# A change to a kernel

A Trainium2 kernel in raw Bass. Each change is traced through the code before it is run; then its result is given, and at the end why.

## The kernel

This version passes the check below. Parts that the changes do not touch are left out, as marked.

~~~python
from contextlib import ExitStack
import numpy as np
import concourse.bass as bass
from concourse import mybir
ALU = mybir.AluOpType
ACT = mybir.ActivationFunctionType
AX = mybir.AxisListType
F32 = mybir.dt.float32
BF16 = mybir.dt.bfloat16
I32 = mybir.dt.int32
U32 = mybir.dt.uint32
U8 = mybir.dt.uint8
P = 128
# ... lines 14 to 19 left out
RING = 4
BANK = 512
# ... lines 22 to 27 left out
def decoder_layer(nc, x, ctxT, ctx_mask, norm1_w, norm2_w, in_wT, in_b, conv_w, conv_b, xp_wT, dt_wT, dt_b,
# ... lines 29 to 31 left out
    DI = out_wT.shape[0]
    NS = A_log.shape[2]
# ... lines 34 to 41 left out
    KD = D // P
    KI = DI // P
    HALF = T // 2
    JT = HALF // P
# ... lines 46 to 73 left out
    with ExitStack() as ctx:
        def sb(name, shape, dt=F32):
            return ctx.enter_context(nc.sbuf_tensor(name, shape, dt))
        def sem(name):
            return ctx.enter_context(nc.semaphore(name))
        psA = ctx.enter_context(nc.psum_tensor("psA", [P, RING, BANK], F32))
# ... lines 80 to 85 left out
        ident = sb("ident", [P, P])
# ... lines 87 to 127 left out
        diag_d = sb("diag_d", [P, KI, P])
# ... lines 129 to 146 left out
        yT = yT_flat.rearrange("p (t d) -> p t d", d=DI)
        zeros = yT_flat[:, 0:4 * D]
        xnT = by_half(carve(2 * KD * HALF))
        xm = by_ring(carve(KI * HALF))
        xd = carve(HALF)
# ... lines 152 to 164 left out
        h_ring = by_ring(carve(8 * HALF))
# ... lines 166 to 239 left out
        bg_full = sem("bg_full")
        bg_by_act, bg_by_dve = sem("bg_by_act"), sem("bg_by_dve")
        opened = sem("opened")
# ... lines 243 to 259 left out
        small_found = sem("small_found")
        slope_ready = sem("slope_ready")
        cubic_step = sem("cubic_step")
        series_step = sem("series_step")
        gate_ready = sem("gate_ready")
        replaced = sem("replaced")
        dt_ready = sem("dt_ready")
        dtu_ready = sem("dtu_ready")
        b_by_act = sem("b_by_act")
        b_by_pool = sem("b_by_pool")
        da_ready = sem("da_ready")
        dbu_full = sem("dbu_full")
        scanned = sem("scanned")
        c_stored = sem("c_stored")
        c_loaded = [sem(f"c_loaded{q}") for q in range(4)]
        carried = sem("carried")
        c_weighed = sem("c_weighed")
        summed = sem("summed")
        y_kept = sem("y_kept")
        diag_ready = sem("diag_ready")
        xb_ready = sem("xb_ready")
        sum01 = sem("sum01")
        base_ready = sem("base_ready")
        ln_stats = sem("ln_stats")
        ln_done = sem("ln_done")
        blocks_ready = sem("blocks_ready")
        score_max = sem("score_max")
        expo = sem("expo")
        sum_inv = sem("sum_inv")
        route_step = sem("route_step")
        gap_exp = sem("gap_exp")
        routed = sem("routed")
        steps_ready = sem("steps_ready")
        xs_zeroed = sem("xs_zeroed")
        xs_sorted = sem("xs_sorted")
        xs_loaded = sem("xs_loaded")
        w_ready = [sem("w_ready0"), sem("w_ready1")]
        tileT_full = sem("tileT_full")
        tileT_ready = sem("tileT_ready")
        hid_full = sem("hid_full")
        hid_ready = sem("hid_ready")
        gelu_ready = sem("gelu_ready")
        turn_full = sem("turn_full")
        hidT_ready = sem("hidT_ready")
        y_full = sem("y_full")
        y_ready = sem("y_ready")
        y_stored = sem("y_stored")
        picked_in = [sem(f"picked_in{q}") for q in range(B)]
        x2_stored = sem("x2_stored")
        x2_first = sem("x2_first")
        x2_middle = sem("x2_middle")
        eps_ready = sem("eps_ready")
        expert_ready = sem("expert_ready")
        fin_step = sem("fin_step")
        fin_root = sem("fin_root")
        stored = sem("stored")
        waits_passed = sem("waits_passed")
        CONSTS = 10
        CHUNKS = NS * KI
        ITEMS = 8
        GROUPS = B // 2
        RUN = ITEMS * CHUNKS
        TAIL = 64
# ... lines 323 to 334 stand in the diff
        CUBIC = [33, 35, 43, 44]
# ... lines 336 to 345 stand in the diff
        for g0 in range(GROUPS):
            for slot_at in range(-1, ITEMS + 1):
                for r in range(CHUNKS):
                    for name, times, shift, by, later in STAGES:
                        if r in times and 0 <= slot_at + shift < ITEMS:
                            now = (g0 * (ITEMS + 2) + slot_at) * CHUNKS + r
                            assert not drained_by[by] or drained_by[by][-1] <= now + later
                            assert len(bg_jobs) < 2 or bg_jobs[-2][2] <= now + 1
                            drained_by[by].append(now + later)
                            bg_at[name, g0 * ITEMS + slot_at + shift, times.index(r)] = (len(bg_jobs), len(drained_by[by]))
                            bg_jobs.append((by, len(drained_by[by]), now + later))
        def filled(name, i, j):
            return bg_at[name, i, j][0] + 1
        def taken(name, i, j):
            return bg_at[name, i, j][1]
        def bg_bank(name, i, j):
            return FILL_BANKS + bg_at[name, i, j][0] % 2
        def alone(engine):
            engine.sem_inc(waits_passed, 1)
        def chunk(c):
            q, n, f = c // CHUNKS, c % CHUNKS // KI, c % KI
            return q, n, f
        def item_at(p):
            q = p // 2
            return p % 2, q, q // 2, q % 2
        def when(c):
            s, r = divmod(c, CHUNKS)
            items = [q if 0 <= q < ITEMS else None for q in (s - 1, s, s + 1, s + 2)]
            return (r, *items)
        order_d = [("score", 0, 0), ("score", 0, 1), ("score", 1, 0), ("score", 1, 1)]
        order_a = []
        for t in range(TT + 2):
            order_d += [("score", t + 2, n) for n in range(2) if t + 2 < TT]
            order_d += [("out", t - 1, 0)] if 1 <= t <= TT else []
            order_a += [("probs", t, n) for n in range(2) if t < TT]
            order_a += [("heads", t - 2, 0)] if t >= 2 else []
        assert len(order_d) == len(order_a) == 3 * TT
        def score_job(t, n):
            return order_d.index(("score", t, n))
        def out_job(t):
            return order_d.index(("out", t, 0))
        def probs_job(t, n):
            return order_a.index(("probs", t, n))
        def heads_job(t):
            return order_a.index(("heads", t, 0))
        GAP_STEP = NT + 1
        SEL_STEP = GAP_STEP + NT + 4
        FIN_NORM = 3 * TT + 1
        FIN_PER = TT + TT + 2 * FIN_NORM + 3
        batch_order = [0, B - 1] + list(range(1, B - 1))
        turn_order = [(k, 2 * q + half) for q in batch_order for half in range(2) for k in range(KD)]
        assert CH == 2 * B and x2_out.offset == x2[:, NT - TT:NT, :].offset
        block = ctx.enter_context(nc.Block())
        loads = [
            (in_w_sb[:, :, :], in_wT.rearrange("(k p) f -> p k f", p=P)),
            (out_w_sb[:, :, :], out_wT.rearrange("(k p) f -> p k f", p=P)),
            (xp_w_sb[:, :, :], xp_wT.rearrange("(k p) f -> p k f", p=P)),
            (dt_w_sb[:, :], dt_wT),
            (write_w_sb[:, :, :], write_wT.rearrange("(k p) f -> p k f", p=P)),
            (read_w_sb[:, :, :], read_wT.rearrange("(k p) f -> p k f", p=P)),
            (wq_sb[:, :, :], Wq.rearrange("(k p) f -> p k f", p=P)),
            (wo_sb[:, :, :], Wo.rearrange("(k p) f -> p k f", p=P)),
            (norm_sb[:, 0, :], norm1_w),
# ... lines 409 to 438 left out
        def _(sp):
# ... lines 440 to 455 left out
            def store_c(i):
                sp.wait_ge(bg_by_act, taken("xd", i, 0))
                sp.dma_start(c_dram[i * NS:(i + 1) * NS, :], xd[R + NS:R + 2 * NS, :]).then_inc(c_stored, 16)
# ... lines 459 to 522 left out
        def _(pool):
            pool.memset(zeros[:, :], 0.0).then_inc(consts_ready, 1)
            pool.memset(ident[:, :], 0.0).then_inc(consts_step, 1)
# ... lines 526 to 534 left out
            pool.affine_select(out=ident[:, :], in_=ident[:, :], compare_op=ALU.not_equal, fill=1.0, base=0,
# ... lines 536 to 548 left out
            for g0 in range(GROUPS):
# ... lines 550 to 555 left out
                def normalise(i):
# ... lines 557 to 559 left out
                    else:
                        pool.wait_ge(bg_full, filled("xnT", i - 1, KD - 1))
                    if i - 3 >= i0:
                        pool.wait_ge(bg_full, filled("mo", i - 3, JT - 1))
# ... lines 564 to 573 left out
                def spread_b(v):
                    q, n = divmod(v, NS)
                    i = i0 + q
                    if n == 0:
                        pool.wait_ge(bg_by_act, taken("uT", i, KI - 1))
                        pool.wait_ge(bg_by_act, taken("bcT", i, 0))
# ... lines 580 to 583 left out
                def weigh_c(c):
                    q, n, f = chunk(c)
                    v = c // KI
                    if f == 0:
                        pool.wait_ge(c_loaded[v % C_SLOTS], 16 * (g0 * ITEMS * NS // C_SLOTS + v // C_SLOTS + 1))
                        u, layer_half, m, h = item_at(q)
                        if h == 0:
                            pool.wait_ge(scanned, g0 * RUN + c + KI)
                            first = c % H_SLOTS
                            pool.tensor_copy(carry[:, u, n, :].unsqueeze(2),
                                             h_ring[:, first:first + KI, HALF - 1:HALF]).then_inc(carried, 1)
                            pool.wait_ge(carried, (g0 * 4 + m * 2 + u) * NS + n + 1)
                    pool.wait_ge(scanned, g0 * RUN + c + 1)
                    pool.tensor_tensor(h_ring[:, c % H_SLOTS, :], h_ring[:, c % H_SLOTS, :],
                                       c_rows[:, v % C_SLOTS, :], ALU.mult).then_inc(c_weighed, 1)
                pool.wait_ge(w_loaded, LOADED)
                for c in range(-2 * CHUNKS, RUN + TAIL):
# ... lines 601 to 605 left out
                    if s is not None and s < 4 and r == XB:
                        add_bias(i0 + s)
                    if p is not None and r == NORM:
                        normalise(i0 + p)
                    if p is not None and r in CUBIC:
                        soften(i0 + p, CUBIC.index(r))
# ... lines 612 to 640 left out
                        .then_inc(y_stored, 16)
                return end
            with pool.Fori(0, E // 2 - 1) as pair:
                for r in range(2):
                    end = keep_results(pair * 2 + r)
                    pool.wait_ge(y_ready, end + 1)
                    alone(pool)
                    load_expert(pool, pair * 2 + (r + 2), r)
            for e in range(E - 2, E):
                tiles = keep_results(e)
            pool.wait_ge(y_stored, tiles * 16)
            alone(pool)
            for t in range(NT):
                for r in range(2):
                    pool.indirect_dma_start(picked[:, r, t, :], None, ys_dram, bass.IndirectOffsetOnAxis(slot[:, r, t:t + 1], 0))\
                        .then_inc(picked_in[t // TT], 16)
        @block.scalar
        def _(act):
            for dst, src in loads[1::2]:
                act.dma_start(dst, src).then_inc(w_loaded, 16)
            act.sem_inc(act_drained, RING)
            act.wait_ge(eps_ready, 2)
            act.wait_ge(w_loaded, LOADED)
            act.activation(lng[:, 1:2], lng[:, 0:1], ACT.Abs).then_inc(act_setup, 1)
            act.activation(alog_sb[:, :, :], alog_sb[:, :, :], ACT.Exp).then_inc(act_setup, 1)
            act.wait_ge(act_setup, 2)
            act.activation(lng[:, 2:3], lng[:, 1:2], ACT.Exp, scale=-1.0).then_inc(act_setup, 1)
            act.wait_ge(act_setup, 3)
            act.activation(lng[:, 3:4], lng[:, 2:3], ACT.Ln, bias=1.0).then_inc(act_setup, 1)
            act.wait_ge(dve_setup, 4)
            act.activation(strip[:, :], strip[:, :], ACT.Exp, scale=lng[:, 5:6]).then_inc(act_setup, 1)
            def drain(job, bank, dst, width=BANK, func=ACT.Copy, **kw):
                act.wait_ge(act_full, job + 1)
                act.activation(dst, psA[:, bank, 0:width], func, **kw).then_inc(act_drained, 1)
            def turned(b, stage, dst, scale=None, shift=0, halves_first=True):
                for j in range(2 * KD):
                    k, half = (j % KD, j // KD) if halves_first else (j // 2, j % 2)
                    kw = {} if scale is None else {"scale": scale[:, k:k + 1]}
                    drain(job_a(b, stage, j), bank_a(stage, j),
                          dst[:, k, shift + half * HALF:shift + (half + 1) * HALF], **kw)
            def root_of(dst, src, scale, ready, eps=0):
                act.wait_ge(*ready)
                act.activation(dst, src, ACT.Sqrt, scale=scale, bias=eps_sb[:, eps:eps + 1]).then_inc(root, 1)
            for g0 in range(GROUPS):
                i0 = g0 * ITEMS
                def bg_drain(name, i, j, dst, func=ACT.Copy, rows=P, **kw):
                    act.wait_ge(bg_full, filled(name, i, j))
                    act.activation(dst, psD[0:rows, bg_bank(name, i, j), :], func, **kw).then_inc(bg_by_act, 1)
                def square(i, j):
                    u, q, m, h = item_at(i - i0)
                    if j == 0:
                        act.wait_ge(x_loaded[u], 16 * (g0 + 1))
                        act.wait_ge(dt_ready, KI * max(i - 1, 0))
                    if m == 1:
                        act.wait_ge(bg_by_dve, taken("mo", i - 4, j))
                    act.activation(unused[:, j, :], xin[:, u, h * JT + j, :], ACT.Square, accum_out=mean_sq[:, j:j + 1])\
                       .then_inc(squares, 1)
                def log_rms(i):
                    act.wait_ge(squares, JT * (i + 1))
                    act.activation(inv_rms[:, 0, :], mean_sq[:, :], ACT.Ln, scale=1.0 / D, bias=eps_sb[:, 0:1]).then_inc(inverse, 1)
                def find_rms(i):
                    if i > 0:
# ... lines 703 to 718 stand in the diff
                                   scale=conv_w_sb[:, f, TAPS - 1:TAPS], bias=tap_bias[:, f:f + 1]).then_inc(tap0_ready, 1)
                def silu_conv(i):
                    for f in range(KI):
                        act.wait_ge(conv_step, (i * KI + f + 1) * TAPS)
                        act.activation(xm[:, f, :], xm[:, f, :], ACT.Silu).then_inc(xm_ready, 1)
                def silu_gate(i):
                    act.wait_ge(bg_by_act, taken("gate", i, KI - 1))
                    for f in range(KI):
                        act.activation(gate[:, f, :], gate[:, f, :], ACT.Silu).then_inc(gate_ready, 1)
                def decline(i, f):
                    n = i * KI + f
                    act.wait_ge(bg_full, filled("z", i, f))
                    act.activation(soft_e[:, f, :], psD[:, bg_bank("z", i, f), :], ACT.Abs, bias=dt_b_sb[:, f:f + 1])\
                       .then_inc(soft_abs, 1)
                    act.wait_ge(soft_abs, n + 1)
                    act.activation(soft_e[:, f, :], soft_e[:, f, :], ACT.Exp, scale=-1.0).then_inc(soft_exp, 1)
                def slope(i, f):
                    n = i * KI + f
                    act.wait_ge(soft_exp, n + 1)
                    if n >= 2:
                        act.wait_ge(replaced, n - 1)
                    act.activation(series[:, f % 2, :], soft_e[:, f, :], ACT.Copy, scale=1.0 / 3.0, bias=-0.5)\
                       .then_inc(slope_ready, 1)
                def logarithms(i):
                    for f in range(KI):
                        act.wait_ge(soft_exp, i * KI + f + 1)
                        if f == 0:
                            act.wait_ge(dt_ready, KI * i)
                        act.activation(soft_ln[:, f, :], soft_e[:, f, :], ACT.Ln, bias=1.0).then_inc(soft_log, 1)
                def spread_b(v, j):
                    q, n = divmod(v, NS)
                    i = i0 + q
                    if n == 0:
                        act.wait_ge(bg_by_act, taken("uT", i, KI - 1))
                    if v >= 2:
                        act.wait_ge(dbu_full, g0 * RUN + (v - 1) * KI)
                    act.activation(g[:, v % 2, j, :], uT[:, i % 2, j, :], ACT.Copy, scale=bc[:, i % 2, j, n:n + 1])\
                       .then_inc(b_by_act, 1)
                def decay(c):
                    q, n, f = chunk(c)
                    i = i0 + q
                    if c % CHUNKS == 0:
                        act.wait_ge(dt_ready, KI * (i + 1))
                    if c >= DA_SLOTS:
                        act.wait_ge(scanned, g0 * RUN + c - DA_SLOTS + 1)
                    act.activation(da_ring[:, c % DA_SLOTS, :], dt[:, i % 2, f, :], ACT.Exp,
                                   scale=negA[:, f, n:n + 1]).then_inc(da_ready, 1)
                for c in range(-2 * CHUNKS, RUN + TAIL):
                    r, k, s, p, p2 = when(c)
                    if 0 <= c + DECAY_AHEAD < RUN:
                        decay(c + DECAY_AHEAD)
# ... lines 770 to 777 stand in the diff
                        j = XNT.index(r - 1)
                        if j == 0 and p >= 2:
                            act.wait_ge(bg_full, filled("gate", i0 + p - 2, KI - 1))
                        bg_drain("xnT", i0 + p, j, xnT[:, p % 2, j, :], scale=norm_sb[:, p // 4, j:j + 1])
                    if p is not None and r - 1 in IN:
                        last_tap(i0 + p, IN.index(r - 1))
                    if s is not None and r - 1 in GATE:
                        f = GATE.index(r - 1)
                        if f == 0 and s >= 1:
                            act.wait_ge(bg_by_dve, taken("turn", i0 + s - 1, JT - 1))
                        bg_drain("gate", i0 + s, f, gate[:, f, :], ACT.Identity, bias=in_b_sb[:, KI + f:KI + f + 1])
                    if p is not None and r == SILU:
# ... lines 790 to 796 stand in the diff
                    if p is not None and r - 1 in BCT:
                        i = i0 + p
                        act.wait_ge(bg_full, filled("bcT", i, 0))
                        act.activation(bc[:, p % 2, :, :], psD[:, bg_bank("bcT", i, 0), 0:JT * 2 * NS]
                                       .rearrange("p (t c) -> p t c", t=JT), ACT.Copy).then_inc(bg_by_act, 1)
                    if p is not None and r - 1 in Z:
                        decline(i0 + p, Z.index(r - 1))
                    if p is not None:
                        for f in range(KI):
                            if r == SLOPE[f]:
                                slope(i0 + p, f)
                    if r == LOGS:
                        if p is not None:
                            logarithms(i0 + p)
                        if p2 is not None:
                            log_rms(i0 + p2)
                    if p2 is not None and r == RMS:
                        find_rms(i0 + p2)
                    if p is not None and r - 1 in UT:
                        i, f = i0 + p, UT.index(r - 1)
                        act.wait_ge(bg_full, filled("uT", i, f))
                        act.activation(uT[:, p % 2, :, f * P:(f + 1) * P], psD[:, bg_bank("uT", i, f), :]
                                       .rearrange("p (t c) -> p t c", t=JT), ACT.Copy).then_inc(bg_by_act, 1)
                for u in range(2):
                    b = g0 * 2 + u
                    turned(b, "oT", oT, shift=1)
                    for j in range(TT // 2):
                        drain(job_a(b, "v", j), bank_a("v", j), v_sb[:, 2 * j:2 * j + 2, :].rearrange("p t d -> p (t d)"))
                    turned(b, "rT", rT, halves_first=False)
                    root_of(rt[:, :], aggr[:, :, 1], 1.0, (ln_stats, b * (4 * TT) + 2 * TT), 1)
                    turned(b, "xaT", xaT)
                    turned(b, "qT", qT, halves_first=False)
                    def exps(t):
                        for n in range(2):
                            act.wait_ge(dve_drained, job_d(b, "score", score_job(t, n)) + 1 + RING)
                            act.activation(prob[:, t % 4, n, :], prob[:, t % 4, n, :], ACT.Exp).then_inc(expo, 1)
                    exps(0)
                    exps(1)
                    for t in range(TT + 2):
                        if t < TT:
                            for n in range(2):
                                j = probs_job(t, n)
                                drain(job_a(b, "probs", j), bank_a("probs", j), probT[:, t % 4, n, :])
                        if t + 2 < TT:
                            exps(t + 2)
                        if t >= 2:
                            j = heads_job(t - 2)
                            act.wait_ge(act_full, job_a(b, "probs", j) + 1)
                            act.activation(attT[:, :, (t - 2) * P:(t - 1) * P], psA[:, bank_a("probs", j), 0:KD * P]
                                           .rearrange("p (k t) -> p k t", k=KD), ACT.Copy).then_inc(act_drained, 1)
                    root_of(rt[:, :], aggr[:, :, 1], 1.0, (ln_stats, b * (4 * TT) + 4 * TT))
            for j, (k, c) in enumerate(turn_order):
                drain(END_A + j, j % RING, x2T[:, k, c * BANK:(c + 1) * BANK])
            act.wait_ge(route_step, GAP_STEP)
            act.activation(rest[:, 1, :], rest[:, 0, :], ACT.Exp).then_inc(gap_exp, 1)
            act.sem_inc(tileT_ready, 1)
            def tile_turned(i):
                act.wait_ge(tileT_full, i + 2)
                act.activation(tileT, psA[:, 0, 0:KD * P].rearrange("p (k t) -> p k t", k=KD), ACT.Copy)\
                   .then_inc(tileT_ready, 1)
            def gelu(i, d=0):
                for n in range(2):
                    act.wait_ge(turn_full, i * 2 + (2 * d + n + 1))
                    act.wait_ge(hid_ready, i * 2 + (2 * d + n + 3))
                    act.activation(act_hid[:, n * BANK:(n + 1) * BANK], hid[:, n * BANK:(n + 1) * BANK], ACT.Gelu)\
                       .then_inc(gelu_ready, 1)
            act.sem_inc(gelu_ready, 2)
            tile_turned(0)
            act.wait_ge(routed, 1)
            with act.Fori(0, E // 2) as pair:
                for r in range(2):
                    first, end = expert_tiles(act, pair * 2 + r)
                    gelu(first)
                    tile_turned(first + 1)
                    with act.Fori(first, end - 1) as i:
                        gelu(i, 1)
                        tile_turned(i + 2)
            for q in range(B):
                for r in range(2):
                    act.wait_ge(fin_step, FIN_PER * q + 2 * TT + r * (FIN_NORM + 3) + 2 * TT)
                    act.activation(frt[:, q % 2, r, :], faggr[:, q % 2, :, 1], ACT.Sqrt, bias=eps_sb[:, 0:1])\
                       .then_inc(fin_root, 1)
        @block.tensor
        def _(pe):
            def claim_a(job):
                pe.wait_ge(act_drained, job + 1)
            def claim_d(job):
                pe.wait_ge(dve_drained, job + 1)
            def turn(b, stage, src, ready=None, first=0):
                for j in range(2 * KD):
                    k, half = j % KD, j // KD
                    if ready is not None and k == 0:
                        pe.wait_ge(ready, first + (half + 1) * JT)
                    claim_a(job_a(b, stage, j))
                    for t in range(JT):
                        mm = pe.transpose(psA[:, bank_a(stage, j), t * P:(t + 1) * P],
                                          src[:, half * JT + t, k * P:(k + 1) * P], ident[:, :])
                    mm.then_inc(act_full, 1)
            def product(out_ap, pairs):
                for i, (lhs, rhs) in enumerate(pairs):
                    mm = pe.matmul(out_ap, lhs, rhs, start=i == 0, stop=i == len(pairs) - 1)
                return mm
            def token_rows(bank, ps, t0, lhs, rhs, tiles):
                for r in range(2):
                    mm = product(ps[:, bank, r * D:(r + 1) * D],
                                 [(lhs[:, k, (t0 + r) * P:(t0 + r + 1) * P], rhs[:, k, :]) for k in range(tiles)])
                return mm
            pe.wait_ge(w_loaded, LOADED)
            pe.wait_ge(consts_ready, CONSTS)
            for m in range(KD):
                claim_d(m)
                product(psD[:, m, 0:B * M].rearrange("p (b m) -> p b m", b=B),
                        [(wk_sb[:, c, m * P:(m + 1) * P], ctx_sb[:, c, :, 0:M]) for c in range(2)])\
                    .then_inc(dve_full, 1)
            for j in range(B // 2):
                claim_d(KD + j)
                for r in range(2):
                    mm = product(psD[:, KD + j, r * D:(r + 1) * D],
                                 [(ctx_sb[:, c, 2 * j + r, :], wv_sb[:, c, :]) for c in range(2)])
                mm.then_inc(dve_full, 1)
            for g0 in range(GROUPS):
                i0 = g0 * ITEMS
                def claim_bg(name, i, j):
                    q = bg_at[name, i, j][0]
                    if q >= 2:
# ... lines 922 to 928 stand in the diff
                    mm.then_inc(bg_full, 1)
                def leave(i, j):
                    claim_bg("mo", i, j)
                    pe.wait_ge(bg_by_dve, taken("turn", i, j))
                    product(psD[:, bg_bank("mo", i, j), 0:D], [(y[:, j % 2, f, :], out_w_sb[:, f, :]) for f in range(KI)])\
                        .then_inc(bg_full, 1)
                def turn_xn(i, k):
                    pe.wait_ge(normed, (i + 1) * JT)
                    claim_bg("xnT", i, k)
                    for t in range(JT):
                        mm = pe.transpose(psD[:, bg_bank("xnT", i, k), t * P:(t + 1) * P], xn[:, t, k * P:(k + 1) * P], ident[:, :])
                    mm.then_inc(bg_full, 1)
                def project_in(name, i, f, column):
                    pe.wait_ge(bg_by_act, taken("xnT", i, KD - 1))
                    claim_bg(name, i, f)
# ... lines 944 to 956 stand in the diff
                    for t in range(JT):
                        mm = pe.transpose(psD[:, bg_bank("bcT", i, 0), t * 2 * NS:(t + 1) * 2 * NS],
                                          xd[R:R + 2 * NS, t * P:(t + 1) * P], ident[R:R + 2 * NS, R:R + 2 * NS])
                    mm.then_inc(bg_full, 1)
                def project_dt(i, f):
                    claim_bg("z", i, f)
                    pe.matmul(psD[:, bg_bank("z", i, f), :], dt_w_sb[:, f * P:(f + 1) * P], xd[0:R, :],
                              start=True, stop=True).then_inc(bg_full, 1)
                def turn_u(i, f):
                    pe.wait_ge(dtu_ready, i * KI + f + 1)
                    claim_bg("uT", i, f)
                    for t in range(JT):
                        mm = pe.transpose(psD[:, bg_bank("uT", i, f), t * P:(t + 1) * P], dtu[:, f, t * P:(t + 1) * P], ident[:, :])
                    mm.then_inc(bg_full, 1)
                def fill(c):
                    if c % KI == 0:
                        pe.wait_ge(b_by_act, JS * (g0 * ITEMS * NS + c // KI + 1))
                        pe.wait_ge(b_by_pool, g0 * ITEMS * NS + c // KI + 1)
                    if c >= FILL_BANKS:
                        pe.wait_ge(scanned, g0 * RUN + c - FILL_BANKS + 1)
                    for j in range(JT):
# ... lines 978 to 998 stand in the diff
                claim_d(job_d(2 * g0, "mem", 0) + RING - 1)
                if g0 == 0:
                    pe.wait_ge(diag_ready, KI)
                for c in range(-2 * CHUNKS, RUN + TAIL):
                    r, k, s, p, p2 = when(c)
                    if 0 <= c + FILL_AHEAD < RUN:
                        fill(c + FILL_AHEAD)
                    if 0 <= c - SUM_AFTER < RUN:
                        add_y(c - SUM_AFTER)
                    if k is not None and r in TURN:
                        turn_y(i0 + k, TURN.index(r))
                    if k is not None and r in MO:
                        leave(i0 + k, MO.index(r))
                    if p is not None and r in XNT:
# ... lines 1013 to 1020 stand in the diff
                        project_dt(i0 + p, Z.index(r))
                    if p is not None and r in UT:
                        turn_u(i0 + p, UT.index(r))
                    if s is not None and r in GATE:
                        project_in("gate", i0 + s, GATE.index(r), KI + GATE.index(r))
                pe.wait_ge(bg_by_dve, taken("mo", i0 + ITEMS - 1, JT - 1))
                for u in range(2):
                    b = g0 * 2 + u
                    pe.wait_ge(o2_again, b * 16 + 16)
                    turn(b, "oT", o2)
                    pe.wait_ge(act_drained, job_a(b, "oT", 2 * KD) + RING)
                    pe.wait_ge(blocks_ready, b * 3 + 1)
                    for j in range(TT // 2):
                        claim_a(job_a(b, "v", j))
                        token_rows(bank_a("v", j), psA, 2 * j, oT[:, :, 1:T + 1], write_w_sb, KD).then_inc(act_full, 1)
                    for j, (i, half) in enumerate(MEM_S):
                        lo, hi = max(P * i, half * HALF), (half + 1) * HALF
                        claim_d(job_d(b, "mem", j))
                        product(psD[:, bank_d("mem", j), 0:hi - lo],
                                [(oT[:, k, P * i:P * i + P], oT[:, k, 1 + lo:1 + hi]) for k in range(KD)]).then_inc(dve_full, 1)
                    pe.wait_ge(act_drained, job_a(b, "v", TT // 2) + RING)
                    pe.wait_ge(dve_drained, job_d(b, "mem", len(MEM_S)) + RING)
                    for j in range(2 * KD):
                        k, half = j // 2, j % 2
                        claim_a(job_a(b, "rT", j))
                        tiles = [i for i in range(TT) if (i, half) in MEM_S]
                        for i in tiles:
                            lo, hi = max(P * i, half * HALF), (half + 1) * HALF
                            at0 = sm_first[(i, half)]
                            mm = pe.matmul(psA[:, bank_a("rT", j), lo - half * HALF:HALF], v_sb[:, i, k * P:(k + 1) * P],
                                           sm_flat[:, at0:at0 + hi - lo], start=i == 0, stop=i == tiles[-1])
                        mm.then_inc(act_full, 1)
                    pe.wait_ge(act_drained, job_a(b, "rT", 2 * KD) + RING)
                    for j in range(TT // 2):
                        claim_d(job_d(b, "rp", j))
                        token_rows(bank_d("rp", j), psD, 2 * j, rT, read_w_sb, KD).then_inc(dve_full, 1)
                    turn(b, "xaT", xa, ln_done, b * (2 * TT))
                    for j in range(2 * KD):
                        f, half = j // 2, j % 2
                        if f == 0:
                            pe.wait_ge(act_drained, job_a(b, "xaT", (half + 1) * KD) + RING)
                        claim_a(job_a(b, "qT", j))
                        product(psA[:, bank_a("qT", j), :], [(wq_sb[:, k, f * P:(f + 1) * P],
                                xaT[:, k, half * HALF:(half + 1) * HALF]) for k in range(KD)]).then_inc(act_full, 1)
                    pe.wait_ge(act_drained, job_a(b, "qT", 2 * KD) + RING)
                    pe.wait_ge(blocks_ready, b * 3 + 3)
                    def scores(t):
                        for n in range(2):
                            j = score_job(t, n)
                            claim_d(job_d(b, "score", j))
                            bank = psD[:, bank_d("score", j), :]
                            pe.matmul(bank, qT[:, n, t * P:(t + 1) * P], kblk[:, n, :, :].rearrange("p h m -> p (h m)"),
                                      start=True, stop=False)
                            pe.matmul(bank.rearrange("p (h m) -> p h m", h=8), mask_ones[:, :], mask_row[0:1, bass.ds(b, 1), :].broadcast_to([1, 8, M]),
                                      start=False, stop=True).then_inc(dve_full, 1)
                    def turn_probs(t):
                        for n in range(2):
                            j = probs_job(t, n)
                            pe.wait_ge(expo, b * (2 * TT) + (2 * t + n + 1))
                            claim_a(job_a(b, "probs", j))
                            for q in range(4):
                                mm = pe.transpose(psA[:, bank_a("probs", j), q * P:(q + 1) * P],
                                                  prob[:, t % 4, n, q * P:(q + 1) * P], ident[:, :])
# ... lines 1084 to 1093 left out
                    def turn_heads(t):
# ... lines 1095 to 1097 left out
                        for k in range(KD):
                            mm = pe.transpose(psA[:, bank_a("probs", j), k * P:(k + 1) * P],
                                              att[:, t % 2, k * P:(k + 1) * P], ident[:, :])
# ... lines 1101 to 1116 left out
            def turn_x2(q):
                for j, (k, c) in enumerate(turn_order):
                    if c // 2 == q:
                        claim_a(END_A + j)
                        for t in range(4):
                            mm = pe.transpose(psA[:, j % RING, t * P:(t + 1) * P],
                                              x2[:, 4 * c + t, k * P:(k + 1) * P], ident[:, :])
                        mm.then_inc(act_full, 1)
            def logits(q):
                j = batch_order.index(q)
# ... lines 1127 to 1149 left out
            def turn_tile(i):
                pe.wait_ge(xs_loaded, i * 16 + 16)
                pe.wait_ge(tileT_ready, i + 1)
                for k in range(KD):
                    mm = pe.transpose(psA[:, 0, k * P:(k + 1) * P],
                                      tile_in[:, k * P:(k + 1) * P], ident[:, :])
# ... lines 1156 to 1162 left out
            def turn_hidden(i, d=0):
                for n in range(2):
                    pe.wait_ge(gelu_ready, i * 2 + (2 * d + n + 3))
                    pe.wait_ge(hidT_ready, i * 2 + (2 * d + n + 3))
                    for k in range(4):
                        mm = pe.transpose(psA[:, 1 + n, k * P:(k + 1) * P],
                                          act_hid[:, (4 * n + k) * P:(4 * n + k + 1) * P], ident[:, :])
# ... lines 1170 to 1200 left out
        def _(dve):
# ... lines 1202 to 1229 left out
            for f in range(KI):
                dve.tensor_scalar(diag_d[:, f, :], ident[:, :], d_sb[:, f:f + 1], None, ALU.mult).then_inc(diag_ready, 1)
# ... lines 1232 to 1272 left out
            for g0 in range(GROUPS):
                i0 = g0 * ITEMS
                def bg_wait(name, i, j):
                    dve.wait_ge(bg_full, filled(name, i, j))
# ... lines 1277 to 1296 left out
                def convolve(i, f, tap):
# ... lines 1298 to 1301 left out
                    if cols == 1:
                        dve.wait_ge(bg_full, filled("in", i, f))
# ... lines 1304 to 1306 left out
                    last = dve.scalar_tensor_tensor(xm[:, f, cols:], bank[:, 0:HALF - cols], conv_w_sb[:, f, tap:tap + 1],
                                                    xm[:, f, cols:], op0=ALU.mult, op1=ALU.add)
                    last.then_inc(conv_step, 1)
                    if cols == TAPS - 1:
# ... lines 1311 to 1316 left out
                        dve.tensor_tensor(xm[:, f, 0:cols], xm[:, f, 0:cols], halo_sum[:, which, f, :], ALU.add).then_inc(conv_step, 1)
# ... lines 1318 to 1339 left out
                def times_u(i, f):
                    dve.wait_ge(dt_ready, i * KI + f + 1)
                    dve.tensor_tensor(dtu[:, f, :], dt[:, i % 2, f, :], xm[:, f, :], ALU.mult).then_inc(dtu_ready, 1)
                def scan(c):
# ... lines 1344 to 1347 left out
                    if c >= H_SLOTS:
                        dve.wait_ge(summed, g0 * RUN + c - H_SLOTS + 1)
                    dve.wait_ge(da_ready, g0 * RUN + c + 1)
                    dve.wait_ge(dbu_full, g0 * RUN + c + 1)
                    dve.tensor_tensor_scan(h_ring[:, c % H_SLOTS, :], da_ring[:, c % DA_SLOTS, :], psD[:, c % FILL_BANKS, :],
                                           0.0 if h == 0 else carry[:, u, n, f:f + 1], ALU.mult, ALU.add)\
                       .then_inc(scanned, 1)
                for c in range(-2 * CHUNKS, RUN + TAIL):
# ... lines 1356 to 1358 left out
                    if p is not None and r == 0 and item_at(p)[3] == 1:
# ... lines 1360 to 1362 left out
                    if k is not None and r - 2 in MO:
                        leave(i0 + k, MO.index(r - 2))
                    if p is not None:
# ... lines 1366 to 1369 left out
                        if r - 2 in Z:
                            add_dt_b(i0 + p, Z.index(r - 2))
                    if k is not None and r - 1 in TURN:
                        gate_y(i0 + k, TURN.index(r - 1))
                    if p is not None:
# ... lines 1375 to 1385 left out
                for u in range(2):
                    b = g0 * 2 + u
                    dve.memset(oT[:, :, 0:1], 0.0).then_inc(blocks_ready, 1)
                    for j, (i, half) in enumerate(MEM_S):
                        lo, hi = max(P * i, half * HALF), (half + 1) * HALF
                        at0 = sm_first[(i, half)]
# ... lines 1392 to 1513 left out
            def copy_turned(i, d=0):
                for n in range(2):
                    dve.wait_ge(turn_full, i * 2 + (2 * d + n + 3))
                    dve.tensor_copy(hidT[:, 4 * n:4 * n + 4, :].rearrange("p k t -> p (k t)"), psA[:, 1 + n, :])\
# ... lines 1518 to 1611 left out
~~~

## The check

Each version is built for the chip and then run in the instruction-level simulator with its race detector on. The run must end, and the outputs must be finite and agree with the reference within bounds. A version can fail by a data race, a semaphore race, a deadlock, NaN or inf, wrong values, a read of memory that it has not written, or a refusal by the build. The simulator fills memory that was never written with NaN and refuses most reads of bytes that still belong to an earlier tile. The race detector takes semaphore waits and drains, with what follows from them, as order. Queue order serves between TensorE's matmuls and transposes, except in the row-tile case below; on another engine it does not order a compute instruction's write after an earlier compute instruction's read, whatever the distance. It also counts as data races, when nothing orders them, two engines on one PSUM bank and 32-partition quadrant, reads included; two matmuls from different row tiles of one tiling mode into one bank and quadrant; and two Pool instructions in which different Q7 cores both read or both write the same 16 partitions, the cores being counted from each operand's start partition. A wait on an engine's compute instruction covers its earlier compute instructions. Most reads of SBUF or PSUM bytes last written under another tensor's name are refused, padding included.

## Change 1, to the kernel above

~~~diff
--- before.py
+++ after.py
@@ -323,12 +323,13 @@
         DA_SLOTS, H_SLOTS, C_SLOTS = 6, 8, 4
         FILL_BANKS = 2
         FILL_AHEAD, SUM_AFTER, DECAY_AHEAD, WEIGH_AFTER = 2, 6, 4, 4
-        XB, NORM, KEEP_Y = 1, 1, 6
+        XB, NORM = 1, 1
+        KEEP_Y = [3, 4, 5, 6]
         XNT = [3, 4]
         IN = [6, 9, 12, 15]
         SQUARE = [8, 11, 14, 17]
         SILU = 21
-        XD, BCT = [23], [25]
+        XD, XD_HALVES, BCT = [23], [23, 24], [26]
         Z = [27, 29, 31, 33]
         SLOPE, LOGS, RMS = [31, 33, 41, 42], 36, 38
         SMALL = [30, 32, 34, 36]
@@ -336,10 +337,10 @@
         SERIES = [37, 38, 45, 46]
         REPLACE, FINISH, TIMES = [39, 40, 48, 49], [41, 42, 51, 52], [43, 44, 54, 55]
         UT = [45, 46, 55, 56]
-        TURN, MO = [46, 49, 52, 55], [49, 52, 54, 57]
-        GATE = [57, 59, 61, 62]
+        TURN, MO = [46, 49, 52, 55], [50, 53, 56, 59]
+        GATE = [58, 60, 61, 62]
         STAGES = (("turn", TURN, -1, "dve", 1), ("mo", MO, -1, "dve", 2), ("xnT", XNT, 1, "act", 1), ("in", IN, 1, "dve", 4),
-                  ("xd", XD, 1, "act", 1), ("bcT", BCT, 1, "act", 1), ("z", Z, 1, "dve", 2),
+                  ("xd", XD, 1, "act", 2), ("bcT", BCT, 1, "act", 1), ("z", Z, 1, "dve", 2),
                   ("uT", UT, 1, "act", 1), ("gate", GATE, 0, "act", 1))
         bg_at, drained_by = {}, {"act": [], "dve": []}
         bg_jobs = []
@@ -703,16 +704,16 @@
                         act.wait_ge(normed, JT * i)
                     act.wait_ge(inverse, 2 * i + 1)
                     act.activation(inv_rms[:, 1, :], inv_rms[:, 0, :], ACT.Exp, scale=-0.5).then_inc(inverse, 1)
-                def keep_y(i):
-                    act.wait_ge(summed, (i + 1) * CHUNKS)
-                    if i == 0:
+                def keep_y(i, f):
+                    act.wait_ge(summed, (i + 1) * CHUNKS - KI + f + 1)
+                    if i == 0 and f == 0:
                         act.wait_ge(xs_zeroed, ZEROED)
-                    for j in range(JT):
-                        act.activation(yT[:, j, :], psA[:, j, :], ACT.Copy).then_inc(y_kept, 1)
+                    act.activation(yT[:, :, f * P:(f + 1) * P], psA[:, f, :].rearrange("p (t c) -> p t c", t=JT), ACT.Copy)\
+                       .then_inc(y_kept, 1)
                 def last_tap(i, f):
                     act.wait_ge(bg_full, filled("in", i, f))
-                    if i > i0 and f == 0:
-                        act.wait_ge(opened, JT * i)
+                    if i > i0:
+                        act.wait_ge(opened, KI * (i - 1) + f + 1)
                     if i == 0 and f == 0:
                         act.wait_ge(tap_ready, 6)
                     act.activation(xm[:, f, :], psD[:, bg_bank("in", i, f), :], ACT.Identity,
@@ -770,8 +771,8 @@
                     for j in range(JS):
                         if (c + 6 - j) % KI == 0 and 0 <= (c + 6 - j) // KI < ITEMS * NS:
                             spread_b((c + 6 - j) // KI, j)
-                    if k is not None and r == KEEP_Y:
-                        keep_y(i0 + k)
+                    if k is not None and r in KEEP_Y:
+                        keep_y(i0 + k, KEEP_Y.index(r))
                     if p2 is not None and r in SQUARE:
                         square(i0 + p2, SQUARE.index(r))
                     if p is not None and r - 1 in XNT:
@@ -790,7 +791,7 @@
                         silu_conv(i0 + p)
                     if k is not None and r == SILU:
                         silu_gate(i0 + k)
-                    if p is not None and r - 1 in XD:
+                    if p is not None and r - 2 in XD:
                         i = i0 + p
                         act.wait_ge(c_stored, 16 * i)
                         bg_drain("xd", i, 0, xd[0:R + 2 * NS, :], rows=R + 2 * NS)
@@ -922,7 +923,7 @@
                         by, count, time = bg_jobs[q - 2]
                         pe.wait_ge(bg_by_act if by == "act" else bg_by_dve, count)
                 def turn_y(i, j):
-                    pe.wait_ge(y_kept, i * JT + j + 1)
+                    pe.wait_ge(y_kept, (i + 1) * KI)
                     claim_bg("turn", i, j)
                     for f in range(KI):
                         mm = pe.transpose(psD[:, bg_bank("turn", i, j), f * P:(f + 1) * P], yT[:, j, f * P:(f + 1) * P], ident[:, :])
@@ -944,13 +945,15 @@
                     product(psD[:, bg_bank(name, i, f), :],
                             [(in_w_sb[:, k, column * P:(column + 1) * P], xnT[:, i % 2, k, :]) for k in range(KD)])\
                         .then_inc(bg_full, 1)
-                def project_x(i):
-                    claim_bg("xd", i, 0)
-                    for k in range(KI):
+                def project_x(i, half):
+                    if half == 0:
+                        claim_bg("xd", i, 0)
+                    for k in range(2 * half, 2 * half + 2):
                         pe.wait_ge(xm_ready, i * KI + k + 1)
                         mm = pe.matmul(psD[0:R + 2 * NS, bg_bank("xd", i, 0), :], xp_w_sb[:, k, :], xm[:, k, :],
                                        start=k == 0, stop=k == KI - 1)
-                    mm.then_inc(bg_full, 1)
+                    if half == 1:
+                        mm.then_inc(bg_full, 1)
                 def turn_bc(i):
                     claim_bg("bcT", i, 0)
                     pe.wait_ge(bg_by_act, taken("xd", i, 0))
@@ -978,21 +981,20 @@
                         mm = pe.transpose(psD[:, c % FILL_BANKS, j * P:(j + 1) * P],
                                           g[:, (c // KI) % 2, j, c % KI * P:(c % KI + 1) * P], ident[:, :])
                     mm.then_inc(dbu_full, 1)
-                def open_y(i):
+                def open_y(i, f):
+                    if i > i0:
+                        pe.wait_ge(y_kept, (i - 1) * KI + f + 1)
                     for j in range(JT):
-                        if i > i0:
-                            pe.wait_ge(y_kept, (i - 1) * JT + j + 1)
-                        for f in range(KI):
-                            mm = pe.matmul(psA[:, j, f * P:(f + 1) * P], xm[:, f, j * P:(j + 1) * P], diag_d[:, f, :],
-                                           start=f == 0, stop=False, skip_group_check=True)
-                        mm.then_inc(opened, 1)
+                        mm = pe.matmul(psA[:, f, j * P:(j + 1) * P], xm[:, f, j * P:(j + 1) * P], diag_d[:, f, :],
+                                       start=j == 0, stop=False, skip_group_check=True)
+                    mm.then_inc(opened, 1)
                 def add_y(c):
                     q, n, f = chunk(c)
-                    if c % CHUNKS == 0:
-                        open_y(i0 + q)
+                    if n == 0:
+                        open_y(i0 + q, f)
                     pe.wait_ge(c_weighed, g0 * RUN + c + 1)
                     for j in range(JT):
-                        mm = pe.matmul(psA[:, j, f * P:(f + 1) * P], h_ring[:, c % H_SLOTS, j * P:(j + 1) * P], ident[:, :],
+                        mm = pe.matmul(psA[:, f, j * P:(j + 1) * P], h_ring[:, c % H_SLOTS, j * P:(j + 1) * P], ident[:, :],
                                        is_transpose=True, start=False, stop=n == NS - 1, skip_group_check=True)
                     mm.then_inc(summed, 1)
                 claim_a(job_a(2 * g0, "oT", 0) + RING - 1)
@@ -1013,8 +1015,8 @@
                         turn_xn(i0 + p, XNT.index(r))
                     if p is not None and r in IN:
                         project_in("in", i0 + p, IN.index(r), IN.index(r))
-                    if p is not None and r in XD:
-                        project_x(i0 + p)
+                    if p is not None and r in XD_HALVES:
+                        project_x(i0 + p, XD_HALVES.index(r))
                     if p is not None and r in BCT:
                         turn_bc(i0 + p)
                     if p is not None and r in Z:
~~~

### Trace

1. Hunks in order.
 - Constants: `KEEP_Y` becomes four steps, `XD_HALVES = [23, 24]`, `BCT` 26, `MO` and `GATE` move, and the "xd" drain goes from +1 to +2.
 - `keep_y(i, f)`: psA bank f to columns f of yT, with `summed` and `y_kept`.
 - `last_tap`: a per-f wait on `opened`.
 - ACT loop: calls `keep_y` on four steps and drains xd at r=25.
 - `turn_y`: waits for `(i + 1) * KI`.
 - `project_x`: two halves on one psD bank.
 - `open_y`/`add_y`: psA bank is now f, columns are j.
 - PE loop: `XD_HALVES` calls.

2. Sizes. XNT has two entries, so KD=2. The f lists hold four and the TURN list holds JT, so KI=JT=4. P=128 gives HALF=512 and DI=512. The slot length implied by GATE ending at 62 and TAIL=64 is 64, so NS=16.

3. Build-time asserts. Jobs per slot as (r, drain time, engine):
 - xnT 3/4A, 4/5A; in 6/10D, 9/13D, 12/16D, 15/19D; xd 23/25A; bcT 26/27A.
 - z 27/29D, 29/31D, 31/33D, 33/35D; uT 45/46A; turn 46/47D; uT 46/47A.
 - turn 49/50D; mo 50/52D; turn 52/53D; mo 53/55D; turn 55/56D; uT 55/56A; mo 56/58D; uT 56/57A.
 - gate 58/59A; mo 59/61D; gate 60/61A, 61/62A, 62/63A.
 DVE times 47, 50, 52, 53, 55, 56, 58, 61 never fall. ACT times 25, 27, 46, 47, 56, 57, 59, 61, 62, 63 never fall.
 The two-back assert has its tight cases at uT 46 (46≤47), uT 55 (mo 55≤56), mo 56 (turn 56≤57), uT 56 (56≤57), gate 58 (mo 58≤59) and gate 61 (mo 61≤62). All hold. Edge slots drop whole stages, so the job two back is only older.

4. Does the engine order match the table? PE emits turn, mo, xnT, in, xd, bcT, z, uT, gate, as STAGES lists them. DVE runs `leave` at r-2 in MO (52, 55, 58, 61) and `gate_y` at r-1 in TURN (47, 50, 53, 56), which is the table's order. ACT drains xd at `r - 2 in XD`, 25, and bcT at 27. The counts agree.

5. psA bits. `open_y(i, f)` writes bank f columns 0..127 with `start=j == 0`, which clears bank f only, then columns 128..511 with start=False. The Trainium skill's PSUM page says such a start clears the whole 2 KiB bank and that later writes without it overwrite where the bit is clear. So j=1..3 overwrite the previous item. Does opening f=1 spoil sums in f=0? Chunk 0 already added to bank 0, but f=1 clears only bank 1. Under the old layout a start on one step would have hit other f columns; here bank and f coincide. Every `add_y(c)` with n=0 follows its own `open_y` on the PE queue, and the bits are then set, so it adds.

6. Values. psA[:, f, j*P:] holds token tile j by channel tile f. `keep_y` views it as [P, 4, 128] and writes `yT[:, :, f * P:(f + 1) * P]`, so yT[:, j, f*P:] receives tile (j, f), exactly what `turn_y` reads. The yT carve length is left out; `yT[:, j, :]` with d=DI for JT tiles fits four entries. ScalarE may read fp32 PSUM and write SBUF.

7. `keep_y` wait. Item 0, f=0: 64-4+1=61; chunk 60 (n=15, f=0) makes `summed` 61. Item 0, f=3: 64. Item 7, f=1: 512-4+2=510, chunk 61 of that item. Bank f has its last write before ACT reads it. Can PE write bank f during that read? The next write is `open_y(i+1, f)`, which waits `y_kept >= i * KI + f + 1`; ACT increments in f order, giving exactly that count. PE meanwhile writes other banks. This closes the bank conflict.
 At i=i0 there is no wait. In group 1, PE has passed `claim_a(job_a(2 * g0, "oT", 0) + RING - 1)`, and the kept copies of item 7 precede `turn_y(7)`, which waits for 32.

8. Cycle check. `summed` for f=0 comes at PE r=2 and is kept at ACT r=3; f=3 comes at r=5 and is kept at r=6. `open_y` asks at r=6, 7, 8, 9 for copies issued at 3, 4, 5, 6. PE at r=5 also fills chunk 7, whose B spread is issued up to six steps ahead, and `decay` runs four ahead. No backward edge appears. PE `in` at r=6 claims xnT's r=4 drain, and ACT there waits only on PE r=3.

9. Does `keep_y(i+1, f)` overwrite yT while `turn_y(i)` reads it? TURN ends at 55 and gate fills at 58 to 62 of the same slot. ACT waited `bg_full` for gate before the next r=3, and the matmuls complete in order, so the reads are done. In slot 8 there is no gate, but the next `keep_y` is a group later.

10. xm. `last_tap(i, f)` writes xm[:, f] while `open_y(i-1, f)` may read it. The new wait is KI*(i-1)+f+1: for i=1, f=0 it is 1, for f=3 it is 4, and `open_y(0, f)` increments to f+1. For i=9 (i0=8), f=2 gives 35, and `open_y(8, 2)` makes 35. Each f waits for itself, so dropping the f==0 blanket wait loses nothing. Timing: opens are at r=6..9, taps at 7, 10, 13, 16, so there is no cycle.

11. `project_x`. Halves take k=0,1 at r=23 and k=2,3 at r=24, with start at k=0 and stop at k=3. Between them come a fill to psD bank 0 and sums to psA; xd sits in bank 2 or 3 and no bg job lies at 24, so no other start clears its bits. One `bg_full` increment follows the second half; ACT waits for it at 25. `turn_bc` at 26 waits `taken("xd")`, and `project_dt` at 27 follows it. The single increment per job is kept.

12. y buffer. `gate_y(2)` overwrites y[:, 0] after waiting turn 2 (PE r=52), behind `leave(0)` at 50. `gate_y(3)` waits turn 3 at 55, behind `leave(1)` at 53. `leave(3)` at 59 waits turn 3 drained at 56. The gate rewrite at ACT r=59 waits `taken("turn", ..., JT - 1)` for f=0. PE gate at 61 claims mo's drain, issued by DVE at r=61; DVE's scan there uses a fill issued two steps earlier, so it proceeds.

13. Unprinted lines might wait on `opened` or `y_kept`; totals per item stay four, so such counts would still be reached. The riskiest new access is ACT reading bank f while PE still sums other banks; `summed` per f and `y_kept` per f in `open_y` close it on both sides. No fault is found, so the forecast is a pass.

Verdict before the run: it passes the check (chance of passing: 88 in 100).

### Result

The version passed the check. It also gave the right result on a Trainium2 chip.

## Why change 1 passed

A near version deadlocked:

~~~text
DeadlockException: Deadlock detected!
simulate(): machine quiescent with 8 timeline(s) still parked — deadlock:
  Core 0: PE waits for ACT, ACT waits for PE.
  The program has branches, so an instruction said to be still to come may never run.
  Core 0: PE is stuck at I-12050 (EventSemaphore, just before kernel.py:898): bg_by_act (Sem111) is 21 and must be >= 22. ACT I-5612 (Activation, kernel.py:689) would add 1, but comes 55 instructions after I-5518, where ACT is stuck; 154 more instructions would add to it.
[cut]
~~~

From that version to this one:

~~~diff
--- before.py
+++ after.py
@@ -339,5 +339,5 @@
         UT = [45, 46, 55, 56]
         TURN, MO = [46, 49, 52, 55], [50, 53, 56, 59]
-        GATE = [58, 61, 62, 63]
+        GATE = [58, 60, 61, 62]
         STAGES = (("turn", TURN, -1, "dve", 1), ("mo", MO, -1, "dve", 2), ("xnT", XNT, 1, "act", 1), ("in", IN, 1, "dve", 4),
                   ("xd", XD, 1, "act", 2), ("bcT", BCT, 1, "act", 1), ("z", Z, 1, "dve", 2),
~~~

The easiest place to break is the end of `GATE`. The stage table lets a fill's drain fall past its slot, as `now + later`, but ACT issues gate drains only under `s is not None and r - 1 in GATE`, and `when` takes `r` from `divmod(c, CHUNKS)`. With 64 chunks a slot, which is inferred since NS is not printed, `r` stops at 63. `GATE = [58, 60, 61, 62]` puts the last drain at 63, so all four are issued.

The near version's `GATE = [58, 61, 62, 63]` needs `r` = 64. PE fills the fourth gate bank, the table counts its drain, and ACT never issues it. The asserts do not catch this, because they compare only times.

The count fits the message. Item 0's front stages give 2+1+1+4 = 8 ACT drains, item 1's give 8 more, and item 0's gates should give 4, making 20. Item 2's two xnT drains should reach 22. With one gate drain missing they reach 21, the value reported. PE's wait is likely `pe.wait_ge(bg_by_act, taken("xnT", i, KD - 1))` in `project_in` for item 2, and ACT likely waits for that "in" fill. The deciding rule comes from the code; the message confirms the count.

The trace in hindsight. The forecast was right. Step 3 came nearest: it lists the last gate as "62/63A" and finds the orders and asserts sound. Neither it nor step 4, which checks the xd and bcT drains, tests whether ACT's loop ever reaches the gate's drain step, the margin the near version lost.

Step 5 rests on the Trainium skill's PSUM page: a matmul without the start flag adds where the bit is set and overwrites where it is clear. Its conclusion stands, because the start at j=0 leaves the bits of columns 128..511 clear, so j=1..3 overwrite.

Step 8 is false in "ACT there waits only on PE r=3": at r=4 ACT also runs `decay`, which waits on `scanned` from DVE, and for j=0, p≥2 it waits for an earlier gate fill. The same step omits `project_in`'s wait for the second xnT drain, issued at r=5.

Step 2's slot length of 64 was a guess from `TAIL` and `GATE`; the near run's missing drain agrees with it. The pass settles step 13's doubt about unprinted waits for this simulated run, and the chip run gave the right result.

To carry over. When a stage table moves a fill near the end of a slot, check that the drain's guard, such as `r - 1 in GATE`, is met by some `r` below CHUNKS; ordering asserts on absolute times do not show it.
